# A change to a kernel

A Trainium2 kernel in raw Bass. Each change is traced through the code before it is run; then its result is given, and at the end why.

## The inputs

From the reference program:

~~~python
kernel_name = 'mk_xattn_seq_d4_seqx_r4_80d237'
~~~

The reference program's inputs, by name, type and shape:

~~~text
x: float32 [4, 512, 512]
ctx_2048: float32 [4, 512, 512]
mask_Bx1xSxS2_ff0: float32 [4, 1, 512, 512]
mask_1x1xSxS2_fc1: float32 [1, 1, 512, 512]
mask_Bx1xSxS2_ff1: float32 [4, 1, 512, 512]
L0_xattn_Wq: float32 [512, 512]
L0_xattn_bq: float32 [512]
L0_xattn_Wk: float32 [512, 128]
L0_xattn_bk: float32 [128]
L0_xattn_Wv: float32 [512, 128]
L0_xattn_bv: float32 [128]
L0_xattn_Wo: float32 [512, 512]
L0_xattn_bo: float32 [512]
L0_xattn_gamma: float32 [512]
L0_xattn_beta: float32 [512]
L1_xattn_ln1_s: float32 [512]
L1_xattn_ln1_b: float32 [512]
L1_xattn_w_qkv: float32 [512, 1536]
L1_xattn_b_qkv: float32 [1536]
L1_xattn_w_ao: float32 [512, 512]
L1_xattn_b_ao: float32 [512]
L1_xattn_ln2_s: float32 [512]
L1_xattn_ln2_b: float32 [512]
L1_xattn_w_q: float32 [512, 512]
L1_xattn_b_q: float32 [512]
L1_xattn_w_kv: float32 [512, 1024]
L1_xattn_b_kv: float32 [1024]
L1_xattn_w_co: float32 [512, 512]
L1_xattn_b_co: float32 [512]
L1_xattn_ln3_s: float32 [512]
L1_xattn_ln3_b: float32 [512]
L1_xattn_w1: float32 [512, 2048]
L1_xattn_b1: float32 [2048]
L1_xattn_w2: float32 [2048, 512]
L1_xattn_b2: float32 [512]
L2_xattn_ln1_w: float32 [512]
L2_xattn_ln1_b: float32 [512]
L2_xattn_ln2_w: float32 [512]
L2_xattn_ln2_b: float32 [512]
L2_xattn_maa_x: float32 [512]
L2_xattn_maa_w1: float32 [512, 160]
L2_xattn_maa_w2: float32 [5, 32, 512]
L2_xattn_maa_stack: float32 [1, 5, 512]
L2_xattn_time_decay: float32 [512]
L2_xattn_td_w1: float32 [512, 64]
L2_xattn_td_w2: float32 [64, 512]
L2_xattn_u: float32 [32, 16, 1]
L2_xattn_Wr: float32 [512, 512]
L2_xattn_Wk: float32 [512, 512]
L2_xattn_Wv: float32 [512, 512]
L2_xattn_Wg: float32 [512, 512]
L2_xattn_Wo: float32 [512, 512]
L2_xattn_gn_w: float32 [512]
L2_xattn_gn_b: float32 [512]
L2_xattn_ffn_maa_k: float32 [512]
L2_xattn_ffn_maa_r: float32 [512]
L2_xattn_Wfk: float32 [512, 512]
L2_xattn_Wfr: float32 [512, 512]
L2_xattn_Wfv: float32 [512, 512]
L3_xattn_ln1_w: float32 [512]
L3_xattn_ln1_b: float32 [512]
L3_xattn_ln2_w: float32 [512]
L3_xattn_ln2_b: float32 [512]
L3_xattn_maa_x: float32 [512]
L3_xattn_maa_w1: float32 [512, 160]
L3_xattn_maa_w2: float32 [5, 32, 512]
L3_xattn_maa_stack: float32 [5, 512]
L3_xattn_time_decay: float32 [512]
L3_xattn_decay_w1: float32 [512, 64]
L3_xattn_decay_w2: float32 [64, 512]
L3_xattn_faaaa: float32 [32, 16]
L3_xattn_Wr: float32 [512, 512]
L3_xattn_Wk: float32 [512, 512]
L3_xattn_Wv: float32 [512, 512]
L3_xattn_Wg: float32 [512, 512]
L3_xattn_Wo: float32 [512, 512]
L3_xattn_gn_w: float32 [512]
L3_xattn_gn_b: float32 [512]
L3_xattn_ffn_maa_k: float32 [512]
L3_xattn_ffn_maa_r: float32 [512]
L3_xattn_ffn_Wk: float32 [512, 512]
L3_xattn_ffn_Wr: float32 [512, 512]
L3_xattn_ffn_Wv: float32 [512, 512]
~~~

## The kernel

This version passes the check below. Parts that the changes do not touch are left out, as marked.

~~~python
from contextlib import ExitStack
import concourse.bass as bass
from concourse import mybir
F32 = mybir.dt.float32
F32R = mybir.dt.float32r
ALU = mybir.AluOpType
ACT = mybir.ActivationFunctionType
AX = mybir.AxisListType
P = 128
B, L, H = 4, 512, 512
C = H // P
FFN = 4
WSLOTS = 3
RING = 3
RING0 = 4
OBANK = 7
LAG = 2
PSLOTS = LAG + 1
# ... lines 19 to 22 left out
for _layer in (2, 3):
    VECTORS += [f'{n}_{_layer}' for n in RWKV_VECTORS]
# ... lines 25 to 31 stand in the diff
SMALL_MAA, SMALL_TD1, SMALL_TD2 = 0, C * 160, C * 224
HEADS = 8
# ... lines 34 to 37 left out
    def reach(self, *label):
        self.count += 1
        assert label not in self.marks, label
        self.marks[label] = self.count
        return self.sem, 1
    def when(self, *label):
        return self.sem, (self.known[label] if self.known is not None else 1)
class Ring:
    def __init__(self, known):
        self.labels, self.known = [], known
    def take(self, *label):
        self.labels.append(label)
        n = len(self.labels) - 1
        return RING0 + n % RING, self.labels[n - RING] if n >= RING else None
    def bank(self, *label):
        return RING0 + (self.known[label] if self.known is not None else 0) % RING
SIGNALS = ['tile_ready', 'scores_ready', 'context_ready', 'mlp_ready', 'vb_ready', 'reduced',
           'act_emptied', 'dve_emptied', 'exp_done', 'act_done', 'scores_taken', 'dve_done', 'inverse_done',
           'pool_done', 'normalised']
LOADS = ['x_in', 'xT_in', 'ctx_in', 'rows_in', 'mask0_in', 'mask1_in', 'mask2_in', 's0_in', 'stack0', 'stack1', 'out_done']
def build(nc, a, known, samples=B):
# ... lines 59 to 68 left out
    ctxT, at = place('ctxT', [P, C, L], at)
    wring, at = place('wring', [P, WSLOTS, C * H], at)
    maskA, at = place('maskA', [P, C, L], at)
    maskB, at = place('maskB', [P, C, L], at)
# ... lines 73 to 82 left out
    stats, at = place('stats', [P, C, 6], at)
    moments, at = place('moments', [P, C, 2], at)
    rstd, at = place('rstd', [P, C], at)
    varep, at = place('varep', [P, C], at)
    minus_half, at = place('minus_half', [P, 32], at)
    top_common = at
    rows, at = place('rows', [P, NROWS, H], at)
    srcT, at = place('srcT', [P, C, L], at)
    v1, at = place('v1', [P, C, H], at)
    v0, _ = place('v0', [P, C, 8, 32], at - 8192)
    oT, at = place('oT', [P, C, L], at)
    probs, at = place('probs', [P, PSLOTS, C, L], at)
    xn, _ = place('xn', [P, C, H], at - 4 * PSLOTS * C * L)
    pT, at = place('pT', [P, 4, C, L], at)
    hidden, _ = place('hidden', [P, 2, C, L], at - 4 * 4 * C * L)
    qstack, at = place('qstack', [96, 2, 4, L], at, F32R)
    kstack, at = place('kstack', [96, 2, 4, L], at, F32R)
# ... lines 100 to 109 left out
    xn2, _ = place('xn2', [P, C, H], at - 16 * C * L)
# ... lines 111 to 133 left out
    with ExitStack() as stack:
        ps = stack.enter_context(nc.psum_tensor('ps', [P, 8, 512], F32))
        sems = {n: stack.enter_context(nc.semaphore(n)) for n in SIGNALS + LOADS + [f'w{i}' for i in range(WSLOTS)]}
        setup_in = stack.enter_context(nc.semaphore('setup_in'))
        sig = {n: Signal(sems[n], (known or {}).get(n)) for n in SIGNALS}
        ring = Ring((known or {}).get('ring'))
        S = sig
        tile_ready, act_emptied, dve_emptied = S['tile_ready'], S['act_emptied'], S['dve_emptied']
        act_done, dve_done, pool_done = S['act_done'], S['dve_done'], S['pool_done']
# ... lines 143 to 162 left out
        def evac_wait(pe, label):
            if label in (act_emptied.known or {}):
                pe.wait_ge(*act_emptied.when(*label))
            else:
                pe.wait_ge(*dve_emptied.when(*label))
        def take(pe, *label):
            bank, before = ring.take(*label)
            if before is not None:
                evac_wait(pe, before)
            return ps[:, bank, :]
        uses = {b: n for n, b in enumerate(BLOCKS)}
        def weights(name):
            return wring[:, uses[name] % WSLOTS, :]
        def w_wait(pe, name):
            n = uses[name]
            pe.wait_ge(sems[f'w{n % WSLOTS}'], 16 * (n // WSLOTS + 1))
        loaded = [0]
        def load_weights(sp, upto, freed):
            while loaded[0] <= uses[upto]:
                n = loaded[0]
                if n >= WSLOTS:
# ... lines 184 to 190 stand in the diff
            LAST[f'up_{i}'] = ('up', i, 3)
        for l in (2, 3):
            LAST |= {f'small_{l}': ('decay', l, 3), f'maa2_{l}': ('mix', l, 'g', 3), f'k_{l}': ('kp', l, 3),
                     f'r_{l}': ('rp', l, 3), f'v_{l}': ('vp', l, 3), f'g_{l}': ('gp', l, 3), f'o_{l}': ('wo', l, 3),
                     f'fk_{l}': ('fk', l, 3), f'fr_{l}': ('fr', l, 3), f'fv_{l}': ('fv', l, 3)}
        def freed(name):
# ... lines 197 to 231 stand in the diff
                for t in range(C):
                    wait(pe, c, t)
                    m = nc.tensor.transpose(tile[:, t * P:(t + 1) * P], src[:, t, c * P:(c + 1) * P],
                                            (ident if matrix is None else matrix)[:, :])
# ... lines 236 to 243 left out
                act.wait_ge(*tile_ready.when('lnT', tag, c))
# ... lines 245 to 264 left out
                return hi[:, idx, :], lo[:, idx, :]
        cross_src = ctxT
# ... lines 267 to 320 stand in the diff
                                pe.wait_ge(*S['normalised'].when(t, m, qc))
# ... lines 322 to 348 stand in the diff
            return stack_counts[(A.tag, g)]
        totals = [0, 0]
        for A in (A0, A1, A2):
# ... lines 352 to 354 left out
        def sp_stack(sp, A, g):
            t, s = A.tag, sems[f'stack{g % 2}']
            def copy(out, in_):
                return sp.dma_start(out.bitcast(F32), in_.bitcast(F32))
            if g >= 2:
                sp.wait_ge(*S['scores_ready'].when(t, 4 * (g - 2) + 3, C - 1))
            elif t > 0:
                sp.wait_ge(*S['scores_ready'].when(t - 1, (31 if t == 1 else 15), C - 1))
            if A.shared:
                if g == 0:
                    for j in range(4):
                        sp.wait_ge(*pool_done.when('qlo', t, j))
                    sp.wait_ge(*pool_done.when('klo', t, 0))
            else:
                sp.wait_ge(*pool_done.when('qlo', t, g))
                sp.wait_ge(*pool_done.when('klo', t, g))
            for part, (q, k) in enumerate(((hi, hi), (lo, hi), (hi, lo))):
                r = part * A.hd
                if A.shared:
                    copy(qstack[r:r + 16, g % 2, :, :], q[16 * g:16 * g + 16, 0:4, :]).then_inc(s, 16)
                    copy(kstack[r:r + 16, g % 2, 0, :], (khi0 if k is hi else klo0)[16 * g:16 * g + 16, :]).then_inc(s, 16)
                else:
                    for i in range(4):
                        copy(qstack[r:r + 32, g % 2, i, :], q[32 * i:32 * i + 32, A.qi(g), :]).then_inc(s, 16)
                        copy(kstack[r:r + 32, g % 2, i, :], k[32 * i:32 * i + 32, A.ki(g), :]).then_inc(s, 16)
        def act_split(act, A, kind, g):
            t = A.tag
            label = ('k', t) if kind == 'k' and A.shared else (kind, t, g)
            act.wait_ge(*tile_ready.when(*label))
            prev = last_split.get(kind)
            if prev is not None:
                act.wait_ge(*pool_done.when(*prev))
            last_split[kind] = (f'{kind}lo', t, g)
            s = 0 if kind == 'q' else 1
            bias = scaled[:, t * C + g:t * C + g + 1] if kind == 'q' else col(A.bk, g)
            nc.scalar.activation(split[:, s, :], ps[:, ring.bank(*label), :], ACT.Identity, bias=bias,
                                 scale=A.scale if kind == 'q' else 1.0).then_inc(*act_emptied.reach(*label))
            if not A.shared and g >= 2:
                act.wait_ge(sems[f'stack{g % 2}'], stack_total(A, g - 2))
            act.wait_ge(*act_emptied.when(*label))
            nc.scalar.activation(A.parts(kind, g)[0], split[:, s, :], ACT.Copy).then_inc(*act_done.reach(f'{kind}hi', t, g))
        last_split = {}
        def pool_split(pool, A, kind, g):
            t, s = A.tag, 0 if kind == 'q' else 1
            high, low = A.parts(kind, g)
            pool.wait_ge(*act_done.when(f'{kind}hi', t, g))
            nc.gpsimd.tensor_tensor(low, split[:, s, :], high.bitcast(F32), ALU.subtract)\
                .then_inc(*pool_done.reach(f'{kind}lo', t, g))
        def act_attention(act, A):
            t = A.tag
# ... lines 405 to 425 stand in the diff
                act.wait_ge(*S['scores_taken'].when(t, n, qc) if A.shared else dve_done.when('sm', t, n, qc))
# ... lines 427 to 456 stand in the diff
                    if tc == 0:
                        dve.wait_ge(*pool_done.when('v0', 'clear'))
                    for par in range(2):
                        o = v0[:, tc, :, :].rearrange('p (g two) d -> p two g d', two=2)[:, par, :, 16 * par:16 * par + 16]
                        i0 = tile[:, 0:128].rearrange('p (g two d) -> p two g d', two=2, d=16)[:, par, :, :]
                        i1 = rows[:, A.rowbv, 0:128].rearrange('p (g two d) -> p two g d', two=2, d=16)[:, par, :, :]
                        ins = nc.vector.tensor_tensor(o, i0, i1, ALU.add)
                    ins.then_inc(*dve_emptied.reach('v', t, tc))
# ... lines 465 to 470 stand in the diff
            def inverse(n):
                for qc in range(C):
                    dve.wait_ge(*S['exp_done'].when(t, n, qc))
# ... lines 474 to 477 left out
                    dve.wait_ge(*tile_ready.when('pT', t, n - PSLOTS, C - 1))
            def add_max(n, qc):
                s = n % PSLOTS
                if A.shared:
                    dve.wait_ge(*S['scores_ready'].when(t, n, qc))
                    src, other, fin = ps[:, qc, :], A.mask[:, qc, :], S['scores_taken'].reach(t, n, qc)
                else:
                    dve.wait_ge(*S['scores_taken'].when(t, n, qc))
                    src, other, fin = probs[:, s, qc, :], neg[:, qc, :], dve_done.reach('sm', t, n, qc)
# ... lines 487 to 493 left out
            for n in range(A.heads + LAG):
# ... lines 495 to 497 left out
                if A.shared:
                    for qc in range(C):
                        if n < A.heads:
                            add_max(n, qc)
                        if qc == 1 and 0 < n <= A.heads:
                            inverse(n - 1)
# ... lines 504 to 510 stand in the diff
                    for step in ('m0', 'm1', 'a0', 'i', 'm2', 'a1', 'm3', 'a2', 'a3'):
                        if step == 'i' and 0 < n <= A.heads:
                            inverse(n - 1)
                        if step[0] == 'm' and n < A.heads:
# ... lines 515 to 525 stand in the diff
                nc.gpsimd.tensor_tensor(x[:, tc, :], x[:, tc, :], rows[:, row, :], ALU.add)\
                    .then_inc(*pool_done.reach('biased', t, tc))
        def pool_attention(pool, A):
# ... lines 529 to 545 stand in the diff
                    nc.gpsimd.tensor_scalar(p, p, row_inv[:, (n - 1) % PSLOTS, qc:qc + 1], 1.0, ALU.mult, ALU.mult)\
                        .then_inc(*S['normalised'].reach(t, n - 1, qc))
        def pool_neg(pool, A):
# ... lines 549 to 551 left out
            ins = None
            for qc in range(C):
                ins = nc.gpsimd.tensor_scalar(neg[:, qc, :], A.mask[:, qc, :], -1.0, 10000.0, ALU.add, ALU.mult)
# ... lines 555 to 558 left out
        def pe_rwkv(pe, l):
# ... lines 560 to 574 left out
            for name in MIXES:
                f = MIX_ROW[name]
                r, part = (32 * f, 0) if f < 4 else (0, 1)
# ... lines 578 to 658 left out
                to_N(pe, take(pe, 'wo', l, tc), weights(f'o_{l}'), gated, tc, fin=tile_ready.reach('wo', l, tc))
# ... lines 660 to 670 left out
            w_wait(pe, f'fv_{l}')
            for c in range(C):
                pe.wait_ge(*act_done.when('kk', l, c))
# ... lines 674 to 680 stand in the diff
                    if c == 0:
                        dve.wait_ge(*pool_done.when('prev', tag))
                    nc.vector.tensor_tensor(sx[:, c, :], xa[:, c, 0:L], xa[:, c, 1:L + 1], ALU.subtract)\
# ... lines 684 to 750 left out
            def heads(ap):
# ... lines 752 to 770 left out
            for c in range(C):
                dve.wait_ge(*act_emptied.when('gnT', l, c))
# ... lines 773 to 793 stand in the diff
                act.wait_ge(*tile_ready.when('z', l, part))
                nc.scalar.activation(z[0:rows_, part, :], ps[0:rows_, ring.bank('z', l, part), :], ACT.Tanh)\
                    .then_inc(*act_emptied.reach('z', l, part))
# ... lines 797 to 845 left out
            for c in range(C):
# ... lines 847 to 850 left out
                nc.scalar.activation(mix[:, 3, c, :], mix[:, 3, c, :], ACT.Square).then_inc(*act_done.reach('kk', l, c))
            for tc in range(C):
                act.wait_ge(*tile_ready.when('fr', l, tc))
# ... lines 854 to 864 stand in the diff
                    m = mix[:, MIX_AT[name], c, :]
                    nc.gpsimd.tensor_tensor(m, m, xa[:, c, 1:L + 1], ALU.add).then_inc(*pool_done.reach('mix', l, name, c))
# ... lines 867 to 874 left out
            for tc in range(C):
                pool.wait_ge(*dve_done.when('gsq', l, tc))
                nc.gpsimd.tensor_scalar(gsq[:, tc, :], gsq[:, tc, :], 1.0 / HS, 1e-5, ALU.mult, ALU.add)\
                    .then_inc(*pool_done.reach('gvar', l, tc))
# ... lines 879 to 886 stand in the diff
                def _(pool):
                    for s in sems.values():
                        nc.gpsimd.sem_clear(s)
            with nc.Block() as block:
                @block.tensor
                def _(pe):
# ... lines 893 to 907 stand in the diff
                            pe.wait_ge(*act_emptied.when('up', i, c))
                        for tc in range(C):
                            for fc in range(C):
# ... lines 911 to 916 stand in the diff
                        up(i)
                        down(i - 1)
                    down(FFN - 1)
                    for l in (2, 3):
                        pe_rwkv(pe, l)
                @block.scalar
                def _(act):
# ... lines 924 to 929 stand in the diff
                    for i in range(FFN):
                        for c in range(C):
                            act.wait_ge(*tile_ready.when('up', i, c))
                            if i >= 2:
                                act.wait_ge(*S['mlp_ready'].when(f'down_{i - 2}'))
                            nc.scalar.activation(hidden[:, i % 2, c, :], ps[:, ring.bank('up', i, c), :],
                                                 ACT.Gelu_apprx_tanh, bias=col(f'b1_{i}', c))\
                                .then_inc(*act_emptied.reach('up', i, c))
                    for l in (2, 3):
                        act_rwkv(act, l)
# ... lines 940 to 987 stand in the diff
                    pool_attention(pool, A2)
                    pool_norm(pool, 'ln3', 1e-5)
                    pool.wait_ge(sems['rows_in'], 48)
                    pool_bias(pool, 'mlp', 0, lambda e, tc: e.wait_ge(*dve_done.when('xn', 'ln3', tc)))
                    for l in (2, 3):
                        pool_rwkv(pool, l)
                @block.sync
# ... lines 995 to 1026 stand in the diff
                    for l in (2, 3):
                        load_weights(sp, f'fv_{l}', freed)
                    fin = dve_done.when('x', 3, C - 1)
# ... lines 1030 to 1041 left out
def _arrays(v):
# ... lines 1043 to 1055 left out
    k2, w2 = np.split(g('w_kv'), 2, 1)
# ... lines 1057 to 1112 left out
~~~

## The check

Each version is built for the chip and then run in the instruction-level simulator with its race detector on. The run must end, and the outputs must be finite and agree with the reference within bounds. A version can fail by a data race, a semaphore race, a deadlock, NaN or inf, wrong values, a read of memory that it has not written, or a refusal by the build. The simulator fills memory that was never written with NaN and refuses most reads of bytes that still belong to an earlier tile.

## Change 1, to the kernel above

~~~diff
--- before.py
+++ after.py
@@ -25,7 +25,7 @@
 COL = {n: C * k for k, n in enumerate(VECTORS)}
 ROWS = {0: ['bv', 'bo', 'gamma', 'beta'], 1: ['bv', 'b_ao', 'bv2', 'b_co', 'b2']}
 NROWS = 4
-BLOCKS = ['kv0', 'q0', 'o0', 'v1', 'q1', 'k1', 'o1', 'v2', 'q2', 'k2', 'o2',
+BLOCKS = ['kv0', 'q0', 'o0', 'q1', 'k1', 'v1', 'o1', 'k2', 'v2', 'q2', 'o2',
           'up_0', 'up_1', 'down_0', 'up_2', 'down_1', 'up_3', 'down_2', 'down_3']
 for _layer in (2, 3):
     BLOCKS += [f'{n}_{_layer}' for n in ('small', 'maa2', 'k', 'r', 'v', 'g', 'o', 'fk', 'fr', 'fv')]
@@ -184,7 +184,7 @@
                     sp.wait_ge(*freed(BLOCKS[n - WSLOTS]))
                 sp.dma_start(wring[:, n % WSLOTS, :], a['blocks'][n]).then_inc(sems[f'w{n % WSLOTS}'], 16)
                 loaded[0] += 1
-        LAST = {'kv0': ('k', 0), 'q0': ('q', 0, 3), 'o0': ('out', 0, 3),
+        LAST = {'kv0': ('v', 0, 3), 'q0': ('q', 0, 3), 'o0': ('out', 0, 3),
                 'v1': ('v', 1, 3), 'q1': ('q', 1, 3), 'k1': ('k', 1, 3), 'o1': ('out', 1, 3),
                 'v2': ('v', 2, 3), 'q2': ('q', 2, 3), 'k2': ('k', 2, 3), 'o2': ('out', 2, 3)}
         for i in range(FFN):
@@ -197,35 +197,46 @@
             if name.startswith('down'):
                 return S['mlp_ready'].when(name)
             return tile_ready.when(*LAST[name])
-        def to_T(pe, tile, w, src, oc, rows_=P, width=H, base_=0, fin=None):
+        def to_T(pe, tile, w, src, oc, base_=0, fin=None, fcs=range(C), ready=None):
+            for fc in fcs:
+                if ready is not None:
+                    ready(fc)
+                m = nc.tensor.matmul(tile, w[:, base_ + fc * H + oc * P:base_ + fc * H + (oc + 1) * P],
+                                     src[:, fc, :], start=(fc == 0), stop=(fc == C - 1))
+            if C - 1 in fcs:
+                m.then_inc(*fin)
+        def to_N(pe, tile, w, src, tc, n=H, base_=0, fin=None, ready=None):
             for fc in range(C):
-                m = nc.tensor.matmul(tile[0:rows_, :], w[:, base_ + fc * width + oc * P:base_ + fc * width + oc * P + rows_],
-                                     src[:, fc, :], start=(fc == 0), stop=(fc == C - 1))
-            m.then_inc(*fin)
-        def to_N(pe, tile, w, src, tc, n=H, base_=0, fin=None):
-            for fc in range(C):
+                if ready is not None:
+                    ready(fc)
                 m = nc.tensor.matmul(tile[:, 0:n], src[:, fc, tc * P:(tc + 1) * P],
                                      w[:, fc * H + base_:fc * H + base_ + n], start=(fc == 0), stop=(fc == C - 1))
             m.then_inc(*fin)
-        def dve_norm(dve, tag, ready, out, version):
-            for tc in range(C):
-                if ready is not None:
-                    ready(dve, tc)
-                nc.vector.bn_stats(stats[:, tc, :], x[:, tc, :]).then_inc(*dve_done.reach('stats', tag, tc))
-            for tc in range(C):
-                dve.wait_ge(*dve_done.when('stats', tag, tc))
-                nc.vector.bn_aggr(moments[:, tc, :], stats[:, tc, :]).then_inc(*dve_done.reach('moments', tag, tc))
-            dve.wait_ge(*pool_done.when('rstd', tag))
-            for tc in range(C):
-                nc.vector.tensor_scalar(out[:, tc, :], x[:, tc, :], moments[:, tc, 0:1], rstd[:, tc:tc + 1],
-                                        ALU.subtract, ALU.mult).then_inc(*dve_done.reach('xn', tag, tc))
+        def dve_stats(dve, tag, tc):
+            nc.vector.bn_stats(stats[:, tc, :], x[:, tc, :]).then_inc(*dve_done.reach('stats', tag, tc))
+            dve.wait_ge(*dve_done.when('stats', tag, tc))
+            nc.vector.bn_aggr(moments[:, tc, :], stats[:, tc, :]).then_inc(*dve_done.reach('moments', tag, tc))
+        def dve_normalise(dve, tag, tc, out):
+            dve.wait_ge(*pool_done.when('rstd', tag, tc))
+            nc.vector.tensor_scalar(out[:, tc, :], x[:, tc, :], moments[:, tc, 0:1], rstd[:, tc:tc + 1],
+                                    ALU.subtract, ALU.mult).then_inc(*dve_done.reach('xn', tag, tc))
+        def dve_norm(dve, tag, out, before, after=None):
+            for tc in range(C + 1):
+                if tc < C:
+                    before(tc)
+                    dve_stats(dve, tag, tc)
+                if tc > 0:
+                    dve_normalise(dve, tag, tc - 1, out)
+                    if after is not None:
+                        after(tc - 1)
         def pool_norm(pool, tag, eps):
-            pool.wait_ge(*dve_done.when('moments', tag, C - 1))
-            nc.gpsimd.tensor_scalar(varep[:, :], moments[:, :, 1], 1.0, eps, ALU.mult, ALU.add)\
-                .then_inc(*pool_done.reach('varep', tag))
-            pool.wait_ge(*pool_done.when('varep', tag))
-            nc.gpsimd.tensor_tensor(rstd[:, :], varep[:, :], minus_half[:, 0:C], ALU.pow)\
-                .then_inc(*pool_done.reach('rstd', tag))
+            for tc in range(C):
+                pool.wait_ge(*dve_done.when('moments', tag, tc))
+                nc.gpsimd.tensor_scalar(varep[:, tc:tc + 1], moments[:, tc, 1:2], 1.0, eps, ALU.mult, ALU.add)\
+                    .then_inc(*pool_done.reach('varep', tag, tc))
+                pool.wait_ge(*pool_done.when('varep', tag, tc))
+                nc.gpsimd.tensor_tensor(rstd[:, tc:tc + 1], varep[:, tc:tc + 1], minus_half[:, 0:1], ALU.pow)\
+                    .then_inc(*pool_done.reach('rstd', tag, tc))
         def pe_turn(pe, tag, src, what, wait, matrix=None):
             for c in range(C):
                 tile = take(pe, what, tag, c)
@@ -267,54 +278,74 @@
         A0 = Attention(0, 16, 8, 128, 'kv0', 128, 'q0', 'kv0', 0, cross_src, 'o0', 0, 'bk0', 0.25, maskA, 0, 1)
         A1 = Attention(1, 32, 4, 512, 'v1', 0, 'q1', 'k1', 0, srcT, 'o1', 1, 'bk1', 32.0 ** -0.5, maskB, 0, 1)
         A2 = Attention(2, 32, 4, 512, 'v2', 0, 'q2', 'k2', 0, cross_src, 'o2', 2, 'bk2', 32.0 ** -0.5, maskA, 2, 3)
-        def pe_q(pe, A, g):
-            to_T(pe, take(pe, 'q', A.tag, g), weights(A.qblk), srcT, g, fin=tile_ready.reach('q', A.tag, g))
-        def pe_k(pe, A, g):
+        def pe_q(pe, A, g, fcs=range(C), tile=None, ready=None):
+            tile = take(pe, 'q', A.tag, g) if tile is None else tile
+            to_T(pe, tile, weights(A.qblk), srcT, g, fcs=fcs, ready=ready, fin=tile_ready.reach('q', A.tag, g) if C - 1 in fcs else None)
+            return tile
+        def pe_k(pe, A, g, fcs=range(C), tile=None, ready=None):
             label = ('k', A.tag) if A.shared else ('k', A.tag, g)
-            to_T(pe, take(pe, *label), weights(A.kblk), A.src, 0 if A.shared else g, base_=A.koff,
-                 fin=tile_ready.reach(*label))
+            tile = take(pe, *label) if tile is None else tile
+            to_T(pe, tile, weights(A.kblk), A.src, 0 if A.shared else g, base_=A.koff, fcs=fcs, ready=ready,
+                 fin=tile_ready.reach(*label) if C - 1 in fcs else None)
+            return tile
+        def pe_values(pe, A):
+            w_wait(pe, A.vblk)
+            for tc in range(C):
+                to_N(pe, take(pe, 'v', A.tag, tc), weights(A.vblk), A.src, tc, n=A.vcols, base_=A.voff,
+                     fin=tile_ready.reach('v', A.tag, tc))
+        def pe_queries(pe, A):
+            w_wait(pe, A.qblk)
+            if A.tag == 0:
+                pe.wait_ge(sems['xT_in'], 16)
+            for g in range(4 if A.shared else 2):
+                pe_q(pe, A, g, ready=(lambda fc: pe.wait_ge(*act_emptied.when('lnT', f'ln{A.tag}', fc))) if A.tag > 0 and g == 0 else None)
         def pe_attention(pe, A):
             t = A.tag
-            w_wait(pe, A.vblk)
-            if A.src is ctxT and t == 0:
+            if t == 0:
+                w_wait(pe, A.kblk)
                 pe.wait_ge(sems['ctx_in'], 16)
+                pe_k(pe, A, 0)
+                pe_queries(pe, A)
+                pe_values(pe, A)
             if t == 1:
-                pe.wait_ge(*act_emptied.when('lnT', 'ln1', C - 1))
-            for tc in range(C):
-                to_N(pe, take(pe, 'v', t, tc), weights(A.vblk), A.src, tc, n=A.vcols, base_=A.voff,
-                     fin=tile_ready.reach('v', t, tc))
-            if A.shared:
-                pe_k(pe, A, 0)
-            w_wait(pe, A.qblk)
-            if t == 0:
-                pe.wait_ge(sems['xT_in'], 16)
-            if t == 2:
-                pe.wait_ge(*act_emptied.when('lnT', 'ln2', C - 1))
-            for g in range(4 if A.shared else 1):
-                pe_q(pe, A, g)
-            if not A.shared:
+                pe_queries(pe, A)
                 w_wait(pe, A.kblk)
                 pe_k(pe, A, 0)
-            for n in range(A.heads + LAG):
+                pe_k(pe, A, 1)
+                pe_values(pe, A)
+            if t == 2:
+                pe_queries(pe, A)
+            part = None
+            for n in range(A.heads + LAG + 1):
                 g, i = divmod(n, 4)
-                if n < A.heads:
-                    if i == 0:
-                        pe.wait_ge(sems[f'stack{g % 2}'], stack_total(A, g))
-                    for qc in range(C):
+                m = n - LAG
+                mg, mi = divmod(m, 4)
+                vg = mg - 1
+                first, final = (vg % 2 == 0, vg % 2 == 1) if A.shared else (True, True)
+                if n < A.heads and i == 0:
+                    pe.wait_ge(sems[f'stack{g % 2}'], stack_total(A, g))
+                for kc in range(C):
+                    if n < A.heads:
                         if n >= 1:
-                            pe.wait_ge(*S['scores_taken'].when(t, n - 1, qc))
-                        m = nc.tensor.matmul(ps[:, qc, :], qstack[0:A.kt, g % 2, i, qc * P:(qc + 1) * P],
-                                             kstack[0:A.kt, g % 2, 0 if A.shared else i, :], start=True, stop=True)
-                        m.then_inc(*S['scores_ready'].reach(t, n, qc))
-                    if not A.shared and g + 1 < A.groups:
-                        if i == 0:
-                            pe_q(pe, A, g + 1)
-                        if i == 1:
-                            pe_k(pe, A, g + 1)
-                m = n - LAG
-                if m >= 0:
-                    mg, mi = divmod(m, 4)
-                    for kc in range(C):
+                            pe.wait_ge(*S['scores_taken'].when(t, n - 1, kc))
+                        nc.tensor.matmul(ps[:, kc, :], qstack[0:A.kt, g % 2, i, kc * P:(kc + 1) * P],
+                                         kstack[0:A.kt, g % 2, 0 if A.shared else i, :], start=True, stop=True)\
+                            .then_inc(*S['scores_ready'].reach(t, n, kc))
+                    if m >= 0 and mi == 0 and vg >= 0:
+                        if kc == 0:
+                            if first and vg > 0:
+                                pe.wait_ge(*act_done.when('context', t, (vg // 2 if A.shared else vg) - 1))
+                            if vg == 0:
+                                for tc in range(C):
+                                    pe.wait_ge(*dve_emptied.when('v', t, tc))
+                        for h in range(4):
+                            evac_wait(pe, ('pT', t, 4 * vg + h, kc))
+                        for h in range(4):
+                            lhs = v0[:, kc, vg, :] if A.shared else v1[:, kc, (4 * vg + h) * 32:(4 * vg + h + 1) * 32]
+                            ins = nc.tensor.matmul(ps[32 * h:32 * h + 32, OBANK, :], lhs, pT[:, h, kc, :],
+                                                   start=(kc == 0 and first), stop=(kc == C - 1 and final))
+                        ins.then_inc(*S['context_ready'].reach(t, vg, kc))
+                    if 0 <= m < A.heads:
                         tile = take(pe, 'pT', t, m, kc)
                         for qc in range(C):
                             if kc == 0:
@@ -322,27 +353,12 @@
                             ins = nc.tensor.transpose(tile[:, qc * P:(qc + 1) * P],
                                                       probs[:, m % PSLOTS, qc, kc * P:(kc + 1) * P], ident[:, :])
                         ins.then_inc(*tile_ready.reach('pT', t, m, kc))
-                    if mi == 3:
-                        first, final = (mg % 2 == 0, mg % 2 == 1) if A.shared else (True, True)
-                        if first and mg > 0:
-                            pe.wait_ge(*act_done.when('context', t, (mg // 2 if A.shared else mg) - 1))
-                        if mg == 0:
-                            for tc in range(C):
-                                pe.wait_ge(*dve_emptied.when('v', t, tc))
-                        for h in range(4):
-                            for kc in range(C):
-                                evac_wait(pe, ('pT', t, 4 * mg + h, kc))
-                        for kc in range(C):
-                            for h in range(4):
-                                lhs = v0[:, kc, mg, :] if A.shared else v1[:, kc, (4 * mg + h) * 32:(4 * mg + h + 1) * 32]
-                                ins = nc.tensor.matmul(ps[32 * h:32 * h + 32, OBANK, :], lhs, pT[:, h, kc, :],
-                                                       start=(kc == 0 and first), stop=(kc == C - 1 and final))
-                        ins.then_inc(*S['context_ready'].reach(t, mg))
+                    if not A.shared and g + 2 < A.groups and kc < 2 and i < 2:
+                        part = (pe_q, pe_k)[i](pe, A, g + 2, fcs=(2 * kc, 2 * kc + 1), tile=None if kc == 0 else part)
             w_wait(pe, A.oblk)
-            for c in range(C):
-                pe.wait_ge(*act_done.when('context', t, c))
-            for tc in range(C):
-                to_N(pe, take(pe, 'out', t, tc), weights(A.oblk), oT, tc, fin=tile_ready.reach('out', t, tc))
+            for tc in range(C):
+                to_N(pe, take(pe, 'out', t, tc), weights(A.oblk), oT, tc, fin=tile_ready.reach('out', t, tc),
+                     ready=(lambda fc: pe.wait_ge(*act_done.when('context', t, fc))) if tc == 0 else None)
         nstack = {0: 6, 1: 24}
         stack_counts = {}
         def stack_total(A, g):
@@ -405,21 +421,19 @@
             if t == 1:
                 act.wait_ge(sems['stack0'], stack_total(A0, 6))
                 act.wait_ge(sems['stack1'], stack_total(A0, 7))
-            if t == 2:
-                act.wait_ge(sems['stack0'], stack_total(A1, 2))
-                act.wait_ge(sems['stack1'], stack_total(A1, 3))
             if A.shared:
                 act_split(act, A, 'k', 0)
-            for g in range(4 if A.shared else 1):
+            for g in range(4 if A.shared else 2):
                 act_split(act, A, 'q', g)
-            if not A.shared:
+            if t == 1:
                 act_split(act, A, 'k', 0)
+                act_split(act, A, 'k', 1)
             def empty(m, kc):
                 if A.owner[kc] != 'a':
                     return
                 act.wait_ge(*tile_ready.when('pT', t, m, kc))
                 if m >= 4:
-                    act.wait_ge(*S['context_ready'].when(t, m // 4 - 1))
+                    act.wait_ge(*S['context_ready'].when(t, m // 4 - 1, kc))
                 nc.scalar.activation(pT[:, m % 4, kc, :], ps[:, ring.bank('pT', t, m, kc), :], ACT.Copy)\
                     .then_inc(*act_emptied.reach('pT', t, m, kc))
             def exp(n, qc):
@@ -427,30 +441,29 @@
                 p = probs[:, n % PSLOTS, qc, :]
                 nc.scalar.activation(p, p, ACT.Exp, bias=row_max[:, n % PSLOTS, qc:qc + 1], scale=-1.0,
                                      accum_out=row_sum[:, n % PSLOTS, qc:qc + 1]).then_inc(*S['exp_done'].reach(t, n, qc))
-            for n in range(A.heads + LAG):
+            for n in range(A.heads + LAG + 1):
                 g, i = divmod(n, 4)
                 m = n - LAG
-                if n < A.heads and not A.shared and g + 1 < A.groups:
-                    if i == 0:
-                        act_split(act, A, 'q', g + 1)
-                    if i == 1:
-                        act_split(act, A, 'k', g + 1)
-                for step in ('e0', 'e1', 'x0', 'e2', 'x1', 'e3', 'x2', 'x3'):
-                    if step[0] == 'e' and m >= 0:
+                if m >= 5 and (m - 1) % 4 == 0 and (not A.shared or (m // 4) % 2 == 0):
+                    vg = m // 4 - 1
+                    c = vg // 2 if A.shared else vg
+                    act.wait_ge(*S['context_ready'].when(t, vg, C - 1))
+                    nc.scalar.activation(oT[:, c, :], ps[:, OBANK, :], ACT.Copy).then_inc(*act_done.reach('context', t, c))
+                for step in ('e0', 'e1', 'x0', 's', 'e2', 'x1', 'e3', 'x2', 'x3'):
+                    if step == 's' and not A.shared and g + 2 < A.groups and i < 2:
+                        act_split(act, A, 'qk'[i], g + 2)
+                    if step[0] == 'e' and 0 <= m < A.heads:
                         empty(m, int(step[1]))
                     if step[0] == 'x' and n < A.heads:
                         exp(n, int(step[1]))
-                if m >= 0 and m % 4 == 3 and (not A.shared or (m // 4) % 2 == 1):
-                    c = m // 8 if A.shared else m // 4
-                    act.wait_ge(*S['context_ready'].when(t, m // 4))
-                    nc.scalar.activation(oT[:, c, :], ps[:, OBANK, :], ACT.Copy).then_inc(*act_done.reach('context', t, c))
-        def dve_attention(dve, A):
+            c = C - 1
+            act.wait_ge(*S['context_ready'].when(t, A.groups - 1, C - 1))
+            nc.scalar.activation(oT[:, c, :], ps[:, OBANK, :], ACT.Copy).then_inc(*act_done.reach('context', t, c))
+        def dve_values(dve, A, tiles):
             t = A.tag
-            if t == 0:
-                dve.wait_ge(sems['rows_in'], 16)
-            if t == 1:
-                dve.wait_ge(sems['rows_in'], 32)
-            for tc in range(C):
+            if t < 2:
+                dve.wait_ge(sems['rows_in'], 16 * (t + 1))
+            for tc in tiles:
                 dve.wait_ge(*tile_ready.when('v', t, tc))
                 tile = ps[:, ring.bank('v', t, tc), :]
                 if A.shared:
@@ -465,6 +478,10 @@
                 else:
                     nc.vector.tensor_tensor(v1[:, tc, :], tile, rows[:, A.rowbv, :], ALU.add)\
                         .then_inc(*dve_emptied.reach('v', t, tc))
+        def dve_attention(dve, A):
+            t = A.tag
+            if t < 2:
+                dve_values(dve, A, range(C))
             dve.wait_ge(sems['mask%d_in' % t], 16)
             if t > 0:
                 dve.wait_ge(*pool_done.when('neg', t))
@@ -504,7 +521,7 @@
                         if m >= 0 and A.owner[qc] == 'd':
                             dve.wait_ge(*tile_ready.when('pT', t, m, qc))
                             if m >= 4:
-                                dve.wait_ge(*S['context_ready'].when(t, m // 4 - 1))
+                                dve.wait_ge(*S['context_ready'].when(t, m // 4 - 1, qc))
                             nc.vector.tensor_copy(pT[:, m % 4, qc, :], ps[:, ring.bank('pT', t, m, qc), :])\
                                 .then_inc(*dve_emptied.reach('pT', t, m, qc))
                 else:
@@ -515,11 +532,12 @@
                             times_mask(n, int(step[1]))
                         if step[0] == 'a' and n < A.heads:
                             add_max(n, int(step[1]))
-            dve.wait_ge(*pool_done.when('biased', t, C - 1))
-            for tc in range(C):
-                dve.wait_ge(*tile_ready.when('out', t, tc))
-                nc.vector.tensor_tensor(x[:, tc, :], ps[:, ring.bank('out', t, tc), :], x[:, tc, :], ALU.add)\
-                    .then_inc(*dve_emptied.reach('out', t, tc))
+        def residual(dve, t, tc):
+            dve.wait_ge(*pool_done.when('biased', t, tc))
+            dve.wait_ge(*tile_ready.when('out', t, tc))
+            nc.vector.tensor_tensor(x[:, tc, :], ps[:, ring.bank('out', t, tc), :], x[:, tc, :], ALU.add)\
+                .then_inc(*dve_emptied.reach('out', t, tc))
+            dve.wait_ge(*dve_emptied.when('out', t, tc))
         def pool_bias(pool, t, row, before):
             for tc in range(C):
                 before(pool, tc)
@@ -529,17 +547,18 @@
             t = A.tag
             if A.shared:
                 pool_split(pool, A, 'k', 0)
-            for g in range(4 if A.shared else 1):
+            for g in range(4 if A.shared else 2):
                 pool_split(pool, A, 'q', g)
-            if not A.shared:
+            if t == 1:
                 pool_split(pool, A, 'k', 0)
+                pool_split(pool, A, 'k', 1)
             for n in range(1, A.heads + 1):
                 g, i = divmod(n - 1, 4)
-                if not A.shared and g + 1 < A.groups:
-                    if i == 0:
-                        pool_split(pool, A, 'q', g + 1)
+                if not A.shared and g + 2 < A.groups:
                     if i == 1:
-                        pool_split(pool, A, 'k', g + 1)
+                        pool_split(pool, A, 'q', g + 2)
+                    if i == 2:
+                        pool_split(pool, A, 'k', g + 2)
                 pool.wait_ge(*S['inverse_done'].when(t, n - 1))
                 for qc in range(C):
                     p = probs[:, (n - 1) % PSLOTS, qc, :]
@@ -674,7 +693,6 @@
             for tc in range(C):
                 to_N(pe, take(pe, 'fv', l, tc), weights(f'fv_{l}'), mix[:, 3], tc, fin=tile_ready.reach('fv', l, tc))
         def dve_rwkv(dve, l):
-            dve_norm(dve, f'a{l}', None, xn2, l)
             def shift_mix(tag, mixes):
                 for c in range(C):
                     dve.wait_ge(*act_emptied.when('lnT', tag, c))
@@ -773,21 +791,27 @@
                 dve.wait_ge(*act_emptied.when('gp', l, c))
                 nc.vector.tensor_tensor(gated[:, c, :], squared[:, c, :], gT[:, c, :], ALU.mult)\
                     .then_inc(*dve_done.reach('gated', l, c))
-            for tc in range(C):
+            def add_wo(tc):
                 dve.wait_ge(*tile_ready.when('wo', l, tc))
                 nc.vector.tensor_tensor(x[:, tc, :], ps[:, ring.bank('wo', l, tc), :], x[:, tc, :], ALU.add)\
                     .then_inc(*dve_emptied.reach('wo', l, tc))
-            dve_norm(dve, f'f{l}', lambda e, tc: e.wait_ge(*dve_emptied.when('wo', l, tc)), xn2, l)
+                dve.wait_ge(*dve_emptied.when('wo', l, tc))
+            dve_norm(dve, f'f{l}', xn2, add_wo)
             shift_mix(f'f{l}', ((1, 'ffn_k', 'xk2'), (2, 'ffn_r', 'xr2')))
-            for tc in range(C):
+            def add_ffn(tc):
                 dve.wait_ge(*act_emptied.when('fr', l, tc))
                 dve.wait_ge(*tile_ready.when('fv', l, tc))
                 nc.vector.tensor_tensor(recT[:, tc, :], ps[:, ring.bank('fv', l, tc), :], gT[:, tc, :], ALU.mult)\
                     .then_inc(*dve_emptied.reach('fv', l, tc))
-            for tc in range(C):
                 dve.wait_ge(*dve_emptied.when('fv', l, tc))
                 nc.vector.tensor_tensor(x[:, tc, :], x[:, tc, :], recT[:, tc, :], ALU.add)\
                     .then_inc(*dve_done.reach('x', l, tc))
+                dve.wait_ge(*dve_done.when('x', l, tc))
+            if l == 2:
+                dve_norm(dve, 'a3', xn2, add_ffn)
+            else:
+                for tc in range(C):
+                    add_ffn(tc)
         def act_rwkv(act, l):
             act_norm(act, f'a{l}', xa, f'ln1_w_{l}', f'ln1_b_{l}', shift=1)
             for part, rows_ in enumerate((128, 32)):
@@ -854,11 +878,10 @@
                 nc.scalar.activation(gT[:, tc, :], ps[:, ring.bank('fr', l, tc), :], ACT.Sigmoid)\
                     .then_inc(*act_emptied.reach('fr', l, tc))
         def pool_rwkv(pool, l):
-            def previous(tag, token, before):
-                before(pool)
+            def previous(tag, token):
                 nc.gpsimd.tensor_copy(xa[:, :, 0:1], ctxT[:, :, token:token + 1]).then_inc(*pool_done.reach('prev', tag))
-            previous(f'a{l}', 1, lambda e: e.wait_ge(*dve_done.when('moments', f'a{l}', C - 1)))
             pool_norm(pool, f'a{l}', 1e-5)
+            previous(f'a{l}', 1)
             for name in MIXES:
                 for c in range(C):
                     pool.wait_ge(*dve_emptied.when('mix', l, name, c))
@@ -879,8 +902,8 @@
                 pool.wait_ge(*pool_done.when('gvar', l, tc))
                 nc.gpsimd.tensor_tensor(ginv[:, tc, :], gsq[:, tc, :], minus_half[:, 0:32], ALU.pow)\
                     .then_inc(*pool_done.reach('ginv', l, tc))
-            previous(f'f{l}', 0, lambda e: e.wait_ge(*dve_done.when('moments', f'f{l}', C - 1)))
             pool_norm(pool, f'f{l}', 1e-5)
+            previous(f'f{l}', 0)
         with nc.Fori(0, samples) as b:
             with nc.Block() as block:
                 @block.gpsimd
@@ -893,15 +916,18 @@
                     pe_attention(pe, A0)
                     pe_norm_turn(pe, 'ln1', xn)
                     pe_attention(pe, A1)
+                    w_wait(pe, A2.kblk)
+                    pe_k(pe, A2, 0)
+                    pe_k(pe, A2, 1)
+                    pe_values(pe, A2)
                     pe_norm_turn(pe, 'ln2', xn)
                     pe_attention(pe, A2)
                     pe_norm_turn(pe, 'ln3', xn)
-                    for c in range(C):
-                        pe.wait_ge(*act_emptied.when('lnT', 'ln3', c))
                     def up(i):
                         w_wait(pe, f'up_{i}')
                         for c in range(C):
-                            to_T(pe, take(pe, 'up', i, c), weights(f'up_{i}'), srcT, c, fin=tile_ready.reach('up', i, c))
+                            to_T(pe, take(pe, 'up', i, c), weights(f'up_{i}'), srcT, c, fin=tile_ready.reach('up', i, c),
+                                 ready=(lambda fc: pe.wait_ge(*act_emptied.when('lnT', 'ln3', fc))) if (i, c) == (0, 0) else None)
                     def down(i):
                         w_wait(pe, f'down_{i}')
                         for c in range(C):
@@ -911,6 +937,8 @@
                                 m = nc.tensor.matmul(ps[:, tc, :], hidden[:, i % 2, fc, tc * P:(tc + 1) * P],
                                                      weights(f'down_{i}')[:, fc * H:(fc + 1) * H],
                                                      start=(i == 0 and fc == 0), stop=(i == FFN - 1 and fc == C - 1))
+                            if i == FFN - 1 and tc < C - 1:
+                                m.then_inc(*S['mlp_ready'].reach('tile', tc))
                         m.then_inc(*S['mlp_ready'].reach(f'down_{i}'))
                     up(0)
                     for i in range(1, FFN):
@@ -924,6 +952,10 @@
                     act_attention(act, A0)
                     act_norm(act, 'ln1', srcT, 'ln1_s', 'ln1_b')
                     act_attention(act, A1)
+                    act.wait_ge(sems['stack0'], stack_total(A1, 2))
+                    act.wait_ge(sems['stack1'], stack_total(A1, 3))
+                    act_split(act, A2, 'k', 0)
+                    act_split(act, A2, 'k', 1)
                     act_norm(act, 'ln2', srcT, 'ln2_s', 'ln2_b')
                     act_attention(act, A2)
                     act_norm(act, 'ln3', srcT, 'ln3_s', 'ln3_b')
@@ -940,48 +972,51 @@
                 @block.vector
                 def _(dve):
                     dve_attention(dve, A0)
-                    dve_norm(dve, 'ln0', lambda e, tc: e.wait_ge(*dve_emptied.when('out', 0, tc)), xn, 0)
-                    for tc in range(C):
+                    def affine(tc):
                         dve.wait_ge(*dve_done.when('xn', 'ln0', tc))
                         nc.vector.tensor_tensor(xn[:, tc, :], xn[:, tc, :], rows[:, 2, :], ALU.mult)\
                             .then_inc(*dve_done.reach('gamma', tc))
-                    for tc in range(C):
                         dve.wait_ge(*dve_done.when('gamma', tc))
                         nc.vector.tensor_tensor(x[:, tc, :], xn[:, tc, :], rows[:, 3, :], ALU.add)\
                             .then_inc(*dve_done.reach('x', 0, tc))
-                    dve_norm(dve, 'ln1', lambda e, tc: e.wait_ge(*dve_done.when('x', 0, tc)), xn, 1)
+                        dve.wait_ge(*dve_done.when('x', 0, tc))
+                        dve_stats(dve, 'ln1', tc)
+                    dve_norm(dve, 'ln0', xn, lambda tc: residual(dve, 0, tc), affine)
+                    for tc in range(C):
+                        dve_normalise(dve, 'ln1', tc, xn)
                     dve_attention(dve, A1)
-                    dve_norm(dve, 'ln2', lambda e, tc: e.wait_ge(*dve_emptied.when('out', 1, tc)), xn, 2)
+                    dve_norm(dve, 'ln2', xn, lambda tc: residual(dve, 1, tc))
+                    dve_values(dve, A2, range(C))
                     dve_attention(dve, A2)
-                    dve_norm(dve, 'ln3', lambda e, tc: e.wait_ge(*dve_emptied.when('out', 2, tc)), xn, 3)
-                    dve.wait_ge(*S['mlp_ready'].when(f'down_{FFN - 1}'))
-                    dve.wait_ge(*pool_done.when('biased', 'mlp', C - 1))
-                    for tc in range(C):
+                    dve_norm(dve, 'ln3', xn, lambda tc: residual(dve, 2, tc))
+                    def add_mlp(tc):
+                        dve.wait_ge(*(S['mlp_ready'].when('tile', tc) if tc < C - 1 else S['mlp_ready'].when(f'down_{FFN - 1}')))
+                        dve.wait_ge(*pool_done.when('biased', 'mlp', tc))
                         nc.vector.tensor_tensor(x[:, tc, :], ps[:, tc, :], x[:, tc, :], ALU.add)\
                             .then_inc(*dve_done.reach('x', 1, tc))
-                    for tc in range(C):
                         dve.wait_ge(*dve_done.when('x', 1, tc))
+                    dve_norm(dve, 'a2', xn2, add_mlp)
                     nc.vector.tensor_copy(pick[:, :].rearrange('p (j h i) -> p j h i', j=HS, h=HEADS),
                                           ident[:, :].rearrange('p (h j) -> p j h', h=HEADS).unsqueeze(3)
                                           .to_broadcast([P, HS, HEADS, HS])).then_inc(*dve_done.reach('pick'))
                     dve.wait_ge(*dve_done.when('pick'))
                     dve_rwkv(dve, 2)
-                    for tc in range(C):
-                        dve.wait_ge(*dve_done.when('x', 2, tc))
                     dve_rwkv(dve, 3)
                 @block.gpsimd
                 def _(pool):
                     nc.gpsimd.memset(v0[:, :, :, :], 0.0).then_inc(*pool_done.reach('v0', 'clear'))
+                    pool_attention(pool, A0)
                     pool.wait_ge(sems['x_in'], 16)
                     pool.wait_ge(sems['rows_in'], 16)
                     pool_bias(pool, 0, A0.rowbo, lambda e, tc: None)
-                    pool_attention(pool, A0)
                     pool_norm(pool, 'ln0', 1e-6)
+                    pool_norm(pool, 'ln1', 1e-5)
                     pool_neg(pool, A1)
-                    pool_norm(pool, 'ln1', 1e-5)
                     pool.wait_ge(sems['rows_in'], 32)
                     pool_bias(pool, 1, A1.rowbo, lambda e, tc: e.wait_ge(*dve_done.when('xn', 'ln1', tc)))
                     pool_attention(pool, A1)
+                    pool_split(pool, A2, 'k', 0)
+                    pool_split(pool, A2, 'k', 1)
                     pool_norm(pool, 'ln2', 1e-5)
                     pool_neg(pool, A2)
                     pool_bias(pool, 2, A2.rowbo, lambda e, tc: e.wait_ge(*dve_done.when('xn', 'ln2', tc)))
@@ -995,32 +1030,36 @@
                 def _(sp):
                     def load(dst, src, name):
                         sp.dma_start(dst, src).then_inc(sems[name], 16)
+                    load_weights(sp, 'kv0', freed)
                     load(ctxT[:, :, :], a['ctxT'][b].rearrange('(c p) t -> p c t', p=P), 'ctx_in')
-                    load_weights(sp, 'kv0', freed)
                     load(srcT[:, :, :], a['xT'][b].rearrange('(c p) t -> p c t', p=P), 'xT_in')
                     load_weights(sp, 'q0', freed)
                     load(rows[:, 0:4, :], a['rows0'].unsqueeze(0).to_broadcast([P, 4, H]), 'rows_in')
                     load(maskA[:, :, :], a['mask0'][b].rearrange('(c p) t -> p c t', p=P), 'mask0_in')
-                    load(x[:, :, :], a['x'][b].rearrange('(c p) t -> p c t', p=P), 'x_in')
-                    load(maskB[:, :, :], a['mask1'].rearrange('(c p) t -> p c t', p=P), 'mask1_in')
-                    load_weights(sp, 'o0', freed)
                     for g in range(A0.groups):
                         sp_stack(sp, A0, g)
-                        if g == 0:
-                            load_weights(sp, 'q1', freed)
+                        if g == 1:
+                            load(x[:, :, :], a['x'][b].rearrange('(c p) t -> p c t', p=P), 'x_in')
+                            load(maskB[:, :, :], a['mask1'].rearrange('(c p) t -> p c t', p=P), 'mask1_in')
+                            load_weights(sp, 'k1', freed)
                     sp.wait_ge(*dve_done.when('x', 0, C - 1))
                     load(rows[:, :, :], a['rows1'][0:NROWS].unsqueeze(0).to_broadcast([P, NROWS, H]), 'rows_in')
                     load(maskA[:, :, :], a['mask2'][b].rearrange('(c p) t -> p c t', p=P), 'mask2_in')
-                    load_weights(sp, 'k1', freed)
-                    for A in (A1, A2):
-                        if A is A2:
-                            load(rows[:, 0, :], a['rows1'][NROWS:].to_broadcast([P, H]), 'rows_in')
-                        for g in range(A.groups):
-                            sp_stack(sp, A, g)
-                            if g == 0:
-                                load_weights(sp, f'o{A.tag}', freed)
-                        if A.tag == 1:
-                            load_weights(sp, 'k2', freed)
+                    load_weights(sp, 'v1', freed)
+                    sp_stack(sp, A1, 0)
+                    sp_stack(sp, A1, 1)
+                    load_weights(sp, 'o1', freed)
+                    sp_stack(sp, A1, 2)
+                    sp_stack(sp, A1, 3)
+                    load_weights(sp, 'k2', freed)
+                    load_weights(sp, 'v2', freed)
+                    load(rows[:, 0, :], a['rows1'][NROWS:].to_broadcast([P, H]), 'rows_in')
+                    load_weights(sp, 'q2', freed)
+                    sp_stack(sp, A2, 0)
+                    sp_stack(sp, A2, 1)
+                    load_weights(sp, 'o2', freed)
+                    sp_stack(sp, A2, 2)
+                    sp_stack(sp, A2, 3)
                     load_weights(sp, 'down_3', freed)
                     sp.wait_ge(*dve_done.when('x', 1, C - 1))
                     load(s0[:, :, :], a['ctx'][b, 2:2 + HS, :].rearrange('(c r) (q j) -> (r q) c j', c=C, j=HS), 's0_in')
~~~

### Trace

1. The diff, in order.
- `BLOCKS` becomes kv0, q0, o0, q1, k1, v1, o1, k2, v2, q2, o2; `LAST['kv0']` becomes `('v', 0, 3)`. Touches `wring` slots and the `w0..w2` counts.
- `to_T` gains partial `fcs`, and `to_T`/`to_N` a `ready` hook.
- `dve_norm` is pipelined per tile with `before`/`after`; `pool_norm` works per column of `varep`/`rstd`.
- `pe_attention`: the projections are reordered, context moves to one head step after the group (bank 7, `context_ready` per kc), and q/k of group g+2 are computed in halves (ring banks 4-6).
- `act_attention`, `dve_values`, `residual` and `pool_attention` follow that order.
- RWKV: `add_wo` and `add_ffn` enter the norms; `previous` follows `pool_norm`.
- Top level: K and V of A2 on PE come before the ln2 turn; ACT and Pool split A2's k before ln2; DVE does A2's values after ln2; the MLP gets per-tile signals; SP loads are reordered.

2. Weight slots. The indices are kv0 0, q0 1, o0 2, q1 3, k1 4, v1 5, o1 6, k2 7, v2 8, q2 9, o2 10. q1 takes slot 0 and waits for `('v', 0, 3)`, now the last use of kv0, since PE issues k, then q, then v. k1 waits for q0's last use, and v1 for `('out', 0, 3)`. o1 takes q1's slot and waits for `('q', 1, 3)`. Does that wait block SP? q group 3 is made at n=4 (g=1, i=0), which needs `stack1` of group 1. SP issues `sp_stack(sp, A1, 1)` before `load_weights(sp, 'o1', freed)`, so it closes. o2 waits for `('k', 2, 3)` at n=5, again after stacks 0 and 1 were issued.

3. Rows. `load(rows[:, 0, :], ...)` overwrites row 0, which A1's value add reads. SP reached it through `sp_stack(sp, A1, 2)`, which waits for `scores_ready(1, 3, 3)`. PE's score for n=3 waits for `scores_taken(1, 2, 3)`, which DVE issues after `dve_values`. The Trainium skill states that DVE's queue is strict FIFO, so the reads precede the load.

4. Halved projections. At n=4, kc=0 the ring takes `pT(2,0)`, then q3; at kc=1 `pT(2,1)`, then q3's second half. The open q3 sum and the transposes occupy three different banks. `pT(2,3)` reuses q3's bank and waits for its evacuation, ACT's step `'s'`, which stands before `'e2'` and `'e3'`. From PE, step `'s'` needs only q3's second half, issued at kc=1. This closes. ACT's wait on `qlo` of group 2 is met, since Pool does that split at its n=2.

5. Context. For A0, vg=0 runs at m=4: kc waits for the evacuations of `pT(0..3, kc)`, then signals, and only then is `pT(4, kc)` taken. The evacuation into `pT[:, 0, kc]` waits for `context_ready(t, 0, kc)`. The copy of bank 7 for c=0 falls at m=9, and the next start, vg=2 at m=12, waits for that copy. The order holds.

6. ln0 and ln1 share `moments` and `rstd`. DVE writes ln1's moments for tc after `dve_normalise` of ln0 tc. Pool writes ln1's `rstd[:, tc]` only after `moments('ln1', tc)`. Pool runs ln0's four columns without needing ln1. A0's residuals need `biased`, all issued before `pool_norm(pool, 'ln0', 1e-6)`. No cycle there.

7. The A1-to-A2 boundary. PE's ring order is out0, out1, out2, out3 of A1, then `pe_k(pe, A2, 0)` and `pe_k(pe, A2, 1)`; no other `take` stands between. `Ring.take` returns `self.labels[n - RING]` with RING = 3. So:
- `('k', 2, 0)` waits for evacuation of `('out', 1, 1)`;
- `('k', 2, 1)` waits for evacuation of `('out', 1, 2)`.
The label `out` is evacuated by DVE in `residual`, through `.then_inc(*dve_emptied.reach('out', t, tc))`.

8. Can DVE reach `residual(dve, 1, 2)` freely? `dve_norm(dve, 'ln2', xn, lambda tc: residual(dve, 1, tc))` runs as follows.
- tc=0: residual 0, stats 0.
- tc=1: residual 1, stats 1, then `dve_normalise(dve, tag, 0, out)`, which begins with `dve.wait_ge(*pool_done.when('rstd', 'ln2', 0))`.
- tc=2: residual 2 comes only now.
So the evacuation of out2 stands behind `rstd('ln2', 0)`.

9. Does Pool give `rstd('ln2', 0)` by then? Its order is `pool_attention(pool, A1)`, `pool_split(pool, A2, 'k', 0)`, `pool_split(pool, A2, 'k', 1)`, `pool_norm(pool, 'ln2', 1e-5)`. The first split closes: residual 1 has freed out1's bank, so k0 is produced, ACT splits it, and Pool goes on. The second waits for `act_done.when('khi', 2, 1)`. ACT reaches that in `act_split(act, A2, 'k', 1)` only after `tile_ready.when('k', 2, 1)`, which PE gives only after `('out', 1, 2)` is evacuated.

10. The ring of waits is therefore: DVE normalise 0 waits for Pool's `rstd('ln2', 0)`; Pool waits in `pool_split(A2, 'k', 1)` for ACT; ACT waits for PE's k tile 1; PE waits for DVE's residual 2; and residual 2 lies behind normalise 0 in DVE's stream. Could a count be met early by another increment? `dve_emptied` is numbered in DVE program order, and DVE, its reporter, is stopped; later counts such as A2's values follow ln2. `pool_done` likewise advances only with Pool's stream. Nothing releases the ring.

11. The remaining places, briefly. ln3 has no A2-style split in front of `pool_norm`; PE's `up` tiles follow its turn. The MLP norm `a2` waits for per-tile signals from PE, which owes DVE nothing in that span. In `f2`/`a3` Pool enters `pool_norm` after work whose inputs precede it. These need no further weight, since execution stops before them.

12. Weighing. The weight slots, row reload, context bank and shared moments are ordered by printed waits. The four-engine cycle at A1's output projection holds on every schedule, because it rests on queue order and fixed ring labels. The forecast is that the run stops there, with DVE, Pool, ACT and PE all waiting.

Verdict before the run: it deadlocks (chance of passing: 3 in 100).

### Result

The version deadlocked.

~~~text
DeadlockException: Deadlock detected!
simulate(): machine quiescent with 31 timeline(s) still parked — deadlock:
  core 0 I-10658: parked on SemWait { wait: SyncWait { sync_type: semaphore, id: 113, ant_name: Some("pool_done"), wait_mode: sem_ge_imm, wait_value: Some(55), wait_reg: None }, receive_overhead_ns: 0 }
  core 0 I-2354: parked on SemWait { wait: SyncWait { sync_type: semaphore, id: 107, ant_name: Some("dve_emptied"), wait_mode: sem_ge_imm, wait_value: Some(79), wait_reg: None }, receive_overhead_ns: 29 }
  core 0 I-5583: parked on SemWait { wait: SyncWait { sync_type: semaphore, id: 100, ant_name: Some("tile_ready"), wait_mode: sem_ge_imm, wait_value: Some(227), wait_reg: None }, receive_overhead_ns: 4 }
  core 0 I-7600: parked on SemWait { wait: SyncWait { sync_type: semaphore, id: 113, ant_name: Some("pool_done"), wait_mode: sem_ge_imm, wait_value: Some(43), wait_reg: None }, receive_overhead_ns: 7 }
  core 0 I-9622: parked on SemWait { wait: SyncWait { sync_type: semaphore, id: 109, ant_name: Some("act_done"), wait_mode: sem_ge_imm, wait_value: Some(23), wait_reg: None }, receive_overhead_ns: 35 }
[cut]
~~~

## Trying a fix

Steps 7 to 10 found this ring: DVE parks on `pool_done` 43, Pool on `act_done` 23, ACT on `tile_ready` 227, PE likely on `dve_emptied` 79. SP's `pool_done` 55 follows from it. Pool must normalise before its second A2 k split.

~~~diff
--- before.py
+++ after.py
@@ -1017,6 +1017,6 @@
                     pool_attention(pool, A1)
                     pool_split(pool, A2, 'k', 0)
+                    pool_norm(pool, 'ln2', 1e-5)
                     pool_split(pool, A2, 'k', 1)
-                    pool_norm(pool, 'ln2', 1e-5)
                     pool_neg(pool, A2)
                     pool_bias(pool, 2, A2.rowbo, lambda e, tc: e.wait_ge(*dve_done.when('xn', 'ln2', tc)))
~~~

The first k split needs only residual 1, which precedes DVE's first ln2 normalise. Pool then supplies every `rstd` column, so residual 2 frees PE's second k tile and the later split closes. Labels renumber with the order. The remaining risk lies behind the stop: `a2` now writes `xn2` while PE may still read `hidden`, and `a3` does so beside the `fv` products. The placement lines are left out, so an overlap cannot be excluded. Chance of passing: 73 in 100.

The patched version passed the check.

The pass confirms that the ring of waits is gone, and it showed no race at `xn2`; the patched version was not run on a chip. The patch cures the fault and keeps the early A2 keys, giving up only the second split's place before the norm. "Pool must normalise before its second A2 k split" is too strong: DVE could run residual 2 ahead of its first normalise. "needs only residual 1" omits SP's `k2` load and ACT's stack waits. The numbers 43, 55, 79 and 227 rest partly on left-out lines.

## Why change 1 failed

The rule, from the code, is that each stream issues its waits in program order, and `RING = 3` fixes whose evacuation a PSUM tile waits for. Before the change, `pool_norm(pool, 'ln2', 1e-5)` ran ahead of all A2 splits, and A2's K was projected after the ln2 turn.

A chip would hang too: its semaphores hold the same waits, and the Trainium skill names unsatisfiable semaphore waits as a cause of hangs (not run).

The trace in hindsight. The forecast of a deadlock was right, and steps 7 to 10 decided it. The result settles step 10's doubt whether another increment frees the ring: none did. Steps 4 to 6 agree with the printed lines, and the patched version keeps those lines. Step 3, and with it step 12's word that the row reload is ordered by printed waits, rests partly on left-out lines: the increment of `scores_taken` for A1 is not printed. Step 11's look at later norms was brief; the patched version's pass found no deadlock there.

To carry over. When a norm is pipelined per tile, or work that takes or frees a ring bank is moved, list each engine's waits in stream order and follow the PSUM ring's reuse labels, checking that no bank's evacuation stands behind a result that itself needs that bank.
